# Retimed step, routing and row-scatter schedule, with the standing-weight load for tile pairs moved into a helper

A Trainium2 kernel in raw Bass, reviewed for correctness before it was run.

## The reference

~~~python
import numpy as np
import jax
import jax.numpy as jnp
def _softmax(x, axis=-1):
    return jax.nn.softmax(x, axis=axis)
def _gelu(x):
    return jax.nn.gelu(x, approximate=True)
def _silu(x):
    return jax.nn.silu(x)
def _sigmoid(x):
    return jax.nn.sigmoid(x)
def _layernorm(x, axis=-1, eps=1e-05):
    m = jnp.mean(x, axis=axis, keepdims=True)
    v = jnp.var(x, axis=axis, keepdims=True)
    return (x - m) / jnp.sqrt(v + eps)
def _scatter_add(tgt, idx, src, axis=0):
    return tgt.at[idx].add(src)
def _segment_sum(src, seg, n):
    return jax.ops.segment_sum(src, seg, n)
kernel_name = 'mk_recurrent_d1_jaxref_r8_319757'
def setup_inputs(seed: int=0):
    np.random.seed(seed)
    _w = jnp.asarray
    def _L0_attn_setup():
        import jax, jax.numpy as jnp
        import numpy as np
        D_MODEL = 128
        N_SCALES = 2
        R_MIN, R_MAX = (0.9, 0.999)
        TH_MIN, TH_MAX = (0.01, 1.0)
        B, S, D_IN = (4, 512, 128)
        D_PER = D_MODEL // N_SCALES
        def _scan_op(q_i, q_j):
            a_i, b_i = q_i
            a_j, b_j = q_j
            return (a_i * a_j, a_j * b_i + b_j)
        key = jax.random.key(seed)
        ks = jax.random.split(key, 16)
        scale = 1.0 / np.sqrt(D_IN)
        inp = {'x': jax.random.normal(ks[0], (B, S, D_IN), jnp.float32)}
        k = 1
        for i in range(N_SCALES):
            inp[f'W_re{i}'] = jax.random.normal(ks[k], (D_IN, D_PER), jnp.float32) * scale
            k += 1
            inp[f'b_re{i}'] = jnp.zeros((D_PER,), jnp.float32)
            inp[f'W_im{i}'] = jax.random.normal(ks[k], (D_IN, D_PER), jnp.float32) * scale
            k += 1
            inp[f'b_im{i}'] = jnp.zeros((D_PER,), jnp.float32)
        inp['W_gate'] = jax.random.normal(ks[k], (D_MODEL, D_MODEL), jnp.float32) * (1.0 / np.sqrt(D_MODEL))
        inp['b_gate'] = jnp.zeros((D_MODEL,), jnp.float32)
        return inp
    _L0_attn_in = _L0_attn_setup()
    def _L0_ffn_setup():
        import jax, jax.numpy as jnp
        import numpy as np
        B, T, D = (1, 128, 128)
        E, S, H = (8, 2, 512)
        key = jax.random.key(seed)
        kx, kg, k1, k2, k3 = jax.random.split(key, 5)
        X = jax.random.normal(kx, (B, T, D), jnp.float32)
        Wg = jax.random.normal(kg, (D, E), jnp.float32) * 0.02
        bg = jnp.zeros((E,), jnp.float32)
        W1 = jax.random.normal(k1, (E, D, H), jnp.float32) * 0.02
        W3 = jax.random.normal(k3, (E, D, H), jnp.float32) * 0.02
        W2 = jax.random.normal(k2, (E, H, D), jnp.float32) * 0.02
        return {'X': X, 'Wg': Wg, 'bg': bg, 'W1': W1, 'W2': W2, 'W3': W3}
    _L0_ffn_in = _L0_ffn_setup()
    _d = {'L0_attn_x': _L0_attn_in['x'], 'L0_attn_W_re0': _L0_attn_in['W_re0'], 'L0_attn_b_re0': _L0_attn_in['b_re0'], 'L0_attn_W_im0': _L0_attn_in['W_im0'], 'L0_attn_b_im0': _L0_attn_in['b_im0'], 'L0_attn_W_re1': _L0_attn_in['W_re1'], 'L0_attn_b_re1': _L0_attn_in['b_re1'], 'L0_attn_W_im1': _L0_attn_in['W_im1'], 'L0_attn_b_im1': _L0_attn_in['b_im1'], 'L0_attn_W_gate': _L0_attn_in['W_gate'], 'L0_attn_b_gate': _L0_attn_in['b_gate'], 'L0_ffn_Wg': _L0_ffn_in['Wg'], 'L0_ffn_bg': _L0_ffn_in['bg'], 'L0_ffn_W1': _L0_ffn_in['W1'], 'L0_ffn_W2': _L0_ffn_in['W2'], 'L0_ffn_W3': _L0_ffn_in['W3']}
    _x0 = _d['L0_attn_x']
    _d['L0_attn_x'] = jax.random.normal(jax.random.fold_in(jax.random.key(seed), 1), (16, 256, 128), dtype=_x0.dtype)
    del _x0
    return _d
def reference(L0_attn_x, L0_attn_W_re0, L0_attn_b_re0, L0_attn_W_im0, L0_attn_b_im0, L0_attn_W_re1, L0_attn_b_re1, L0_attn_W_im1, L0_attn_b_im1, L0_attn_W_gate, L0_attn_b_gate, L0_ffn_Wg, L0_ffn_bg, L0_ffn_W1, L0_ffn_W2, L0_ffn_W3):
    def _L0_attn_ref(x, W_re0, b_re0, W_im0, b_im0, W_re1, b_re1, W_im1, b_im1, W_gate, b_gate):
        import jax, jax.numpy as jnp
        import numpy as np
        D_MODEL = 128
        N_SCALES = 2
        R_MIN, R_MAX = (0.9, 0.999)
        TH_MIN, TH_MAX = (0.01, 1.0)
        B, S, D_IN = (4, 512, 128)
        D_PER = D_MODEL // N_SCALES
        def _scan_op(q_i, q_j):
            a_i, b_i = q_i
            a_j, b_j = q_j
            return (a_i * a_j, a_j * b_i + b_j)
        r_vals = np.linspace(R_MAX, R_MIN, N_SCALES)
        th_vals = np.linspace(TH_MIN, TH_MAX, N_SCALES)
        Ws = [(W_re0, b_re0, W_im0, b_im0), (W_re1, b_re1, W_im1, b_im1)]
        h_scales = []
        for i in range(N_SCALES):
            r = float(r_vals[i])
            theta = float(th_vals[i])
            a_c = np.complex64(r * np.exp(1j * theta))
            W_re, b_re, W_im, b_im = Ws[i]
            b = (x @ W_re + b_re + 1j * (x @ W_im + b_im)).astype(jnp.complex64) * (1.0 - r)
            a = jnp.full(b.shape, a_c, dtype=jnp.complex64)
            _, h = jax.lax.associative_scan(_scan_op, (a, b), axis=1)
            h_scales.append(h.real)
        h = jnp.concatenate(h_scales, axis=-1)
        gate = jax.nn.sigmoid(h @ W_gate + b_gate)
        return gate * h
    def _L0_ffn_ref(X, Wg, bg, W1, W2, W3):
        import jax, jax.numpy as jnp
        import numpy as np
        B, T, D = (1, 128, 128)
        E, S, H = (8, 2, 512)
        logits = jnp.einsum('btd,de->bte', X, Wg) + bg
        topv, topi = jax.lax.top_k(logits, S)
        w = jax.nn.softmax(topv, axis=-1)
        xs = X[:, :, None, :] * w[..., None]
        out = X
        for e in range(E):
            h = jax.nn.silu(jnp.einsum('btsd,dh->btsh', xs, W1[e])) * jnp.einsum('btsd,dh->btsh', xs, W3[e])
            y = jnp.einsum('btsh,hd->btsd', h, W2[e])
            mask = (topi == e)[..., None]
            out = out + jnp.where(mask, y, 0.0).sum(axis=2)
        return out
    x = L0_attn_x
    xn = _layernorm(x, axis=-1)
    s = _L0_attn_ref(xn, L0_attn_W_re0, L0_attn_b_re0, L0_attn_W_im0, L0_attn_b_im0, L0_attn_W_re1, L0_attn_b_re1, L0_attn_W_im1, L0_attn_b_im1, L0_attn_W_gate, L0_attn_b_gate)
    g = _silu(_L0_ffn_ref(xn, L0_ffn_Wg, L0_ffn_bg, L0_ffn_W1, L0_ffn_W2, L0_ffn_W3))
    x = x + s * g
    return x
_drawn_inputs = setup_inputs
def setup_inputs(seed=0):
    import zlib
    import numpy as np
    out = dict(_drawn_inputs(seed))
    spreads = {'L0_attn_b_re0': (0.0, 0.8),
     'L0_attn_b_im0': (0.0, 0.8),
     'L0_attn_b_re1': (0.0, 0.8),
     'L0_attn_b_im1': (0.0, 0.8),
     'L0_attn_b_gate': (0.0, 0.8),
     'L0_ffn_bg': (0.0, 0.8)}
    factors = {'L0_attn_W_re0': 8.0,
     'L0_attn_W_im0': 8.0,
     'L0_attn_W_gate': 8.0,
     'L0_ffn_Wg': 8.0,
     'L0_ffn_W1': 8.0,
     'L0_ffn_W2': 8.0,
     'L0_ffn_W3': 8.0}
    for name, (base, spread) in spreads.items():
        noise = np.random.default_rng([zlib.crc32(name.encode()), seed]).standard_normal(out[name].shape)
        drawn = base * np.exp(spread * noise) if base else spread * noise
        out[name] = jnp.asarray(drawn.astype(out[name].dtype))
    for name, factor in factors.items():
        out[name] = (out[name] * factor).astype(out[name].dtype)
    return out
~~~

## The kernel before

This version passed the check below.

Parts that the change does not touch are left out, as marked.

~~~python
from contextlib import ExitStack
import numpy as np
import concourse.bass as bass
import concourse.mybir as mybir
F32 = mybir.dt.float32
F32R = mybir.dt.float32r
BF16 = mybir.dt.bfloat16
I32 = mybir.dt.int32
U32 = mybir.dt.uint32
ALU = mybir.AluOpType
ACT = mybir.ActivationFunctionType
X = mybir.AxisListType.X
P = 128
B, S, D = 16, 256, 128
TOK = B * S
NT = TOK // P
E, K, HID = 8, 2, 512
NC = HID // P
SC = 2
DP = D // SC
UW = 2 * SC * DP
GT = 8
NG = NT // GT
GB = GT // 2
HT4 = GT // 2
ROWS = K * GT
ROW = D + 1
REG = TOK + 2 * P
IDLE = E * REG
CT = 4
CHUNKS = NT // CT
EC = 3 * NC
EW = EC * P
DUMP = K * TOK
EPS = 1e-5
LOWEST = -3.0e38
R_VALS = np.linspace(0.999, 0.9, SC)
TH_VALS = np.linspace(0.01, 1.0, SC)
MOST = K * TOK // P + E - 1
KNOWN = [6] + [GT * (g + 1) for g in range(NG - 1)]
SURE = [-(-(K * P * n - E * (P - 1)) // P) for n in KNOWN]
LONE = len(KNOWN)
FULL = [min(n, 34) for n in SURE]
PAIRS, REST = (MOST - FULL[-1] - (E - 1)) // 2, E - 1
PHASE = [b - a for a, b in zip([0] + FULL, FULL)] + [PAIRS, REST]
WIDTH = [1] * LONE + [2, 1]
OPENS = [sum(PHASE[:g]) for g in range(LONE + 2)]
UNITS = [w for n, w in zip(PHASE, WIDTH) for _ in range(n)]
J = len(UNITS)
TILE = [sum(UNITS[:j]) for j in range(J)]
TILES = sum(UNITS)
TURN, YB = 12, 8
FIRST_PAIR, WEIGHTS = OPENS[LONE], 3
def phase_of(j):
    return max(g for g in range(LONE + 2) if OPENS[g] <= j)
def mixing_tables():
    blocks = np.zeros((P, SC, 2, 2, P), np.float64)
    sums = np.zeros((2, SC, S), np.float64)
    lag = np.arange(P)[None, :] - np.arange(P)[:, None]
    for i in range(SC):
        a = complex(np.complex64(float(R_VALS[i]) * np.exp(1j * float(TH_VALS[i]))))
        powers = float(np.float32(1.0 - float(R_VALS[i]))) * np.exp(np.log(a) * np.arange(S))
        for part, f in enumerate((powers.real, -powers.imag)):
            blocks[:, i, part, 0] = np.where(lag >= 0, f[np.maximum(lag, 0)], 0.0)
            blocks[:, i, part, 1] = f[lag + P]
            sums[part, i] = np.cumsum(f)
    return blocks.reshape(P, -1).astype(np.float32), sums.reshape(2, -1).astype(np.float32)
STEPS = {
    0: (("turn", 0),), 1: (("gate", 0),), 2: (("back", 0),), 3: (("project", 1, 0),), 4: (("project", 1, 2),),
    5: (("tokens", 2, 0),), 6: (("mix", 1, 0), ("tokens", 2, 1)), 7: (("logits", 2), ("mix", 1, 1)),
    9: (("turn", 1),), 10: (("places", 2), ("gate", 1)), 11: (("back", 1),), 12: (("count", 2),),
    13: (("project", 2, 0),), 14: (("project", 2, 2),), 15: (("mix", 2, 0),), 16: (("tokens", 3, 0),),
    17: (("mix", 2, 1), ("tokens", 3, 1)), 18: (("logits", 3),), 20: (("turn", 2),), 21: (("places", 3), ("gate", 2)),
    22: (("back", 2),), 23: (("count", 3),), 24: (("project", 3, 0),), 25: (("project", 3, 2),),
    27: (("mix", 3, 0),), 28: (("mix", 3, 1),), 30: (("turn", 3),), 31: (("gate", 3),), 32: (("back", 3),),
}
STATS_AT = {2: 0, 3: 10}
NORM_AT = {2: 4, 3: 14}
ROUTE_AT = {2: 8, 3: 19}
ROWS_AT = {2: 11, 3: 22}
SCATTER_AT = {2: 12, 3: 23}
PLAN_AT = {1: 1, 2: 4, 3: 14, 4: 25, 5: 31}
REST_AT = {0: 0, 1: 3, 2: 7, 3: 18, 4: 29}
ROWS_EACH, SCATTER_EACH, EACH = 2, 2, 2
HALF, EARLY = ROWS // 2, K * KNOWN[0]
ROUTE_STEPS, PLAN_STEPS, REST_STEPS = 20, 16, 6
CHOSEN, PAUSE = 17, 14
Y_EARLY = 3
WARM, FILL = 52, 7
SPLIT, LAID = (0, 1, 2, 4, 3, 6), (5, 7)
PLACE = (0, 1, 2, 3, 0, 1, 2, 0)
X_LOAD_AT, XN_STORE_AT = {2: 2, 3: 9}, {2: 9, 3: 18}
TAIL_AT = {52: 0, 53: 1, 54: 2, 55: 3}
DVE_ADDS, POOL_ADDS = {0: 1, 3: 5}, 2
SUMS = sorted([*DVE_ADDS.values(), POOL_ADDS])
def steps_after(t):
    return STEPS.get(t, ())
def sent_down(j):
    if UNITS[j] == 1:
        return [j - 1] if j and UNITS[j - 1] == 2 else [j - 2] if j > 1 and UNITS[j - 2] == 1 else []
    return [j - 2, j - 1] if UNITS[j - 1] == 1 else [j - 1]
def build(nc, x, w_re0, b_re0, w_im0, b_im0, w_re1, b_re1, w_im1, b_im1, w_gate, b_gate,
          w_g, b_g, w1, w2, w3, mix, mix_sums, out):
    rows_dram = nc.dram_tensor("rows_dram", (IDLE + 2 * P, ROW), F32).ap()
    y_dram = nc.dram_tensor("y_dram", (K * TOK, D), F32).ap()
    xn_dram = nc.dram_tensor("xn_dram", (TOK, D), F32).ap()
    x_tiles = x.rearrange("b (h p) d -> p (b h) d", p=P)
    out_tiles = out.rearrange("b (h p) d -> p (b h) d", p=P)
    xn_tiles = xn_dram.rearrange("(p n) d -> p n d", p=P)
    y_tiles = y_dram.rearrange("(s p n) d -> p s n d", p=P, s=K)
    w_proj, b_proj = (w_re0, w_im0, w_re1, w_im1), (b_re0, b_im0, b_re1, b_im1)
    ctx = ExitStack()
    with ctx:
        def sb(name, shape, dt):
            return ctx.enter_context(nc.sbuf_tensor(name, shape, dt))
        def sem(name):
            return ctx.enter_context(nc.semaphore(name))
        ew = sb("ew", [P, E * EC, 2, P], F32R)
        pair = ew[:].rearrange("p c s d -> p (c s d)")[:, 0:K * NT * D].bitcast(F32).rearrange(
            "p (s n d) -> p s n d", s=K, d=D)
        stage = sb("stage", [P, 2 * EW], F32)
        silu = stage[:, 0:2 * HID].rearrange("p (k w) -> p k w", k=2)
        hid = stage[:, 2 * HID:4 * HID].rearrange("p (k w) -> p k w", k=2)
        y = stage[:, 4 * HID:6 * HID].rearrange("p (k d) -> p k d", d=D)
        pair_sum = stage[:, 0:4 * HID].rearrange("p (k w) -> p k w", w=HID)
        WB = 4
# ... lines 127 to 145 left out
        PW = UW + E
# ... lines 147 to 149 left out
        gbias, g_bias = sb("gbias", [P, 1], F32), sb("g_bias", [P, E], F32)
        mix_hi_lo = sb("mix", [P, 2, SC * 4 * P], F32R)
        mix_hi, mix_lo = mix_hi_lo[:, 0], mix_hi_lo[:, 1]
        h_bias = sb("h_bias", [P, 2, D], F32)
        tables = gated[:].rearrange("p i d -> p (i d)")
        ew_raw = [stage[:, 0:EW], stage[:, EW:2 * EW], tables[:, NT * D - EW:],
                  early[:, 2 * GT:4 * GT].rearrange("p i d -> p (i d)")[:, 0:EW]]
        ones, tables = tables[:, 0:P], tables[:, P:]
        mix_raw, tables = tables[:, 0:SC * 4 * P], tables[:, SC * 4 * P:]
# ... lines 159 to 168 left out
        NW = 2 * NC * 2 * P
# ... lines 170 to 181 left out
        NMAX = max(PHASE)
# ... lines 183 to 196 left out
        banks = [ctx.enter_context(nc.psum_tensor(f"bank{i}", [P, 512], F32)) for i in range(8)]
# ... lines 198 to 206 left out
        PAIRS = (2, 3, 0, 1)
# ... lines 208 to 247 left out
        N_CONSTS = 8
        PARTS = len(TAIL_AT)
        PART = NT // PARTS
# ... lines 251 to 267 left out
        def hidden(j, half):
            t = TILE[j] + half
            if UNITS[j] == 2:
                return hid_t[:, t % 4], hid_t_lo[:, t % 4]
            return hid_t[:, t % 2], hid_t[:, 2 + t % 2]
        def row_turn(j):
            return sum(TILE[i] % TURN == TILE[j] % TURN for i in range(j))
        def loaded(eng, first, n, most):
            return nc.values_load_multi_w_load_instructions(
                plan[0:1, first:first + n], engines=[eng], min_val=0, max_val=most,
                skip_runtime_bounds_check_because="the plan is clamped to this range on the chip")[1]
        def sent_by(q, n):
            return sent_late if q == 0 and n >= EARLY else sent[q][n // HALF]
        def half_sent(eng, q, half):
            late = ROWS - EARLY if q == 0 and half else 0
            eng.wait_ge(sent[q][half], 16 * (HALF - late))
            if late:
                eng.wait_ge(sent_late, 16 * late)
# ... lines 286 to 292 left out
        def _(sp):
            def normed(q):
                for half in range(2):
                    sp.wait_ge(xn_done[half], HT4 * (q + 1))
            def tokens(q):
                if q > 1:
                    normed(q - 1 if q > 2 else 0)
                    sp.wait_ge(w_lo_done, SPLIT.index(3) + 1)
                first = 0 if q else HT4
                sp.dma_start(x_of[q][:, first:], x_tiles[:, q * GT + first:(q + 1) * GT, :]
                             ).then_inc(x_in[q % 2], 16)
            def weights(e):
# ... lines 305 to 307 left out
                if e >= WB:
                    sp.wait_ge(w_lo_done, SPLIT.index(max(d for d in range(e) if PLACE[d] == k)) + 1)
                for m, w in enumerate((w1, w3)):
                    sp.dma_start(ew_raw[k][:, m * HID:(m + 1) * HID], w[e]).then_inc(w_in[k], 16)
                sp.dma_start(ew_raw[k][:, 2 * HID:EW].rearrange("p (c d) -> p c d", c=NC),
                             w2[e].rearrange("(c p) d -> p c d", p=P)).then_inc(w_in[k], 16)
            def store_normed(q):
                normed(q)
                sp.dma_start(xn_tiles[:, q * GT:(q + 1) * GT, :], xn[q % 2]).then_inc(xn_out[q % 2], 16)
            sp.dma_start(x_in_sb[:, 0:HT4], x_tiles[:, 0:HT4, :]).then_inc(x_first, 16)
            tokens(0)
            sp.dma_start(g_bias[:], b_g.partition_broadcast(P)).then_inc(consts_in, 16)
            tokens(1)
            weights(0)
            sp.dma_start(sums, mix_sums).then_inc(consts_in, 16)
            for n, b in enumerate(b_proj):
                sp.dma_start(pbias[n % 2:n % 2 + 1, (n // 2) * DP:(n // 2 + 1) * DP],
                             b.unsqueeze(0)).then_inc(consts_in, 16)
            sp.dma_start(gate_raw, w_gate).then_inc(consts_in, 16)
            sp.dma_start(gbias_raw, b_gate.unsqueeze(1)).then_inc(consts_in, 16)
            for e in range(1, 4):
                weights(e)
            store_normed(0)
            weights(4)
            store_normed(1)
            for e in range(5, E):
                weights(e)
            def tiles_at(start, n):
                return rows_dram[bass.ds(start, n * P), :].rearrange("(t p) w -> p t w", p=P)
            pad_rows = pad_row[:].unsqueeze(1).broadcast_to([P, 2, ROW])
            def rows_sent(g):
                if g > LONE:
                    sp.wait_ge(planned, 2 * (g + 1) + 1)
                    return
                if g == LONE:
                    sp.wait_ge(filled, 1)
                    sp.wait_ge(made, 5)
                    sp.dma_start(tiles_at(IDLE, 2), pad_rows).then_inc(pad_out, 16)
                    sp.wait_ge(planned, 2 * LONE + 3)
                    for start in loaded(mybir.EngineType.SP, 2 * J, E, IDLE - 2 * P):
                        sp.dma_start(tiles_at(start, 2), pad_rows).then_inc(pad_out, 16)
                    sp.wait_ge(pad_out, 16 * (E + 1))
                sp.wait_ge(planned, 2 * (g + 1))
                if g == 0:
                    sp.wait_ge(sent[0][0], 16 * HALF)
                    sp.wait_ge(sent[0][1], 16 * (EARLY - HALF))
                else:
                    for half in range(2):
                        half_sent(sp, g - 1, half)
            def load_tail(part):
                n = slice(part * PART, (part + 1) * PART)
                if part == 0:
                    for k in range(2):
                        sp.wait_ge(xn_out[k], 16 * (NG // 2))
                    sp.wait_ge(row_done, ROWS * NG)
                    sp.wait_ge(gated_done, 2 * NG)
                    sp.wait_ge(c_ready, TILE[OPENS[LONE + 1]])
                sp.dma_start(x_all[:, n, :], x_tiles[:, n, :]).then_inc(tail_in, 16)
                sp.dma_start(xn_all[:, n, :], xn_tiles[:, n, :]).then_inc(tail_in, 16)
            starts = []
            for j in range(J):
                for q in (q for q, at in XN_STORE_AT.items() if at == j):
                    store_normed(q)
                for q in (q for q, at in X_LOAD_AT.items() if at == j):
                    tokens(q)
                if j in TAIL_AT:
                    load_tail(TAIL_AT[j])
                if j in OPENS:
                    rows_sent(phase_of(j))
                starts += loaded(mybir.EngineType.SP, j, 1, IDLE)
                k, n = TILE[j] % TURN, UNITS[j]
                if TILE[j] >= TURN:
                    for i in range(n):
                        sp.wait_ge(y_out[k + i], TILE[j] // TURN * 16)
                sp.dma_start(row[:, k:k + n], tiles_at(starts[j], n)).then_inc(row_in[k], 16)
                if n == 2:
                    p = j - FIRST_PAIR
                    if p == 0:
                        sp.wait_ge(gate_ready, 2 * NG)
                    if p >= WEIGHTS:
                        sp.wait_ge(c_ready, TILE[j - WEIGHTS] + 2)
                    col = loaded(mybir.EngineType.SP, J + j, 1, (E - 1) * 2 * EW)[0]
                    sp.dma_start(standing[p % WEIGHTS].bitcast(F32), flat[:, bass.ds(col, NW)].bitcast(F32)
                                 ).then_inc(standing_in[p % WEIGHTS], 16)
            all_results_out(sp)
            for c in range(CHUNKS):
                load_results(sp, c, 0)
            for c in range(CHUNKS):
                sp.wait_ge(res_done, c + 1)
                sp.dma_start(out_tiles[:, c * CT:(c + 1) * CT, :], gated[:, c * CT:(c + 1) * CT, :]
                             ).then_inc(stored, 16)
            sp.wait_ge(stored, 16 * CHUNKS)
        @block.gpsimd
        def _(pool):
            pool.memset(ones, 1.0).then_inc(filled, 1)
            pool.memset(half_power[:], -0.5).then_inc(filled, 1)
            pool.wait_ge(filled, 2)
            pool.affine_select(out=ident[:], in_=ones, compare_op=ALU.is_equal, fill=0.0, base=0,
                               pattern=[[-1, P]], channel_multiplier=1).then_inc(made, 1)
            def inverse_deviation(q):
                pool.wait_ge(var_done, q + 1)
                if q:
                    for half in range(2):
                        pool.wait_ge(xn_done[half], HT4 * q)
                pool.tensor_tensor(rstd[:], var_eps[:], half_power[:], ALU.pow).then_inc(rstd_done, 1)
            def row_ids(q, half):
                n = half * HALF
                if q:
                    half_sent(pool, q - 1, half)
                pool.iota(rows[:, n:n + HALF, D].bitcast(U32), [[1, GT // 2], [TOK, K]], base=q * GT + n // K,
                          channel_multiplier=NT).then_inc(ids_done, 1)
            def scatter_row(q, n):
                i, slot = n // K, n % K
                if n == 0:
                    pool.wait_ge(idx_done, q + 1)
                if n % HALF == 0:
                    pool.wait_ge(ids_done, 2 * q + n // HALF + 1)
                pool.wait_ge(row_done, q * ROWS + n + 1)
                at = slot * GT + i
                pool.indirect_dma_start(
                    out=rows_dram[:, :],
                    out_offset=bass.IndirectOffsetOnAxis(ap=slot_row[:, q % 2, at:at + 1], axis=0),
                    in_=rows[:, n], in_offset=None).then_inc(sent_by(q, n), 16)
            def scatter_result(j):
                pool.wait_ge(y_done, j + 1)
                for t in range(TILE[j], TILE[j] + UNITS[j]):
                    k = t % TURN
                    pool.indirect_dma_start(
                        out=y_dram[:, :],
                        out_offset=bass.IndirectOffsetOnAxis(ap=row[:, k, D:ROW].bitcast(U32), axis=0),
                        in_=y[:, t % YB], in_offset=None,
                        bounds_check=DUMP - 1, oob_is_err=False).then_inc(y_out[k], 16)
            inverse_deviation(0)
            pool.memset(ones_bf[:], 1.0).then_inc(filled, 1)
            pool.memset(keep_sum[:], 1.0).then_inc(filled, 1)
# ... lines 443 to 445 left out
                      allow_small_or_imprecise_dtypes=True).then_inc(made, 1)
            pool.iota(region[:], [[REG, E]], base=0, channel_multiplier=0,
                      allow_small_or_imprecise_dtypes=True).then_inc(made, 1)
            pool.wait_ge(filled, 6)
            pool.affine_select(out=before[:], in_=ones_bf[:], compare_op=ALU.is_gt, fill=0.0, base=0,
                               pattern=[[1, P]], channel_multiplier=-1).then_inc(made, 1)
            pool.iota(pad_row[:, D:ROW].bitcast(U32), [[0, 1]], base=DUMP, channel_multiplier=1).then_inc(made, 1)
            pool.memset(keep_sum[:, :, 0:1], 0.0).then_inc(made, 1)
            pool.iota(steps[:], [[1, NMAX]], base=0, channel_multiplier=0,
                      allow_small_or_imprecise_dtypes=True).then_inc(made, 1)
            pool.memset(used[:], 0.0).then_inc(made, 1)
            pool.memset(hop[:], float(REG)).then_inc(made, 1)
            pool.memset(base[:], 0.0).then_inc(made, 1)
            pool.memset(extra[:, 0:E - 1], float(P - 1)).then_inc(made, 1)
            pool.memset(extra[:, E - 1:], float(2 * P - 1)).then_inc(made, 1)
            pool.memset(spare[:, 0:E - 1], 0.0).then_inc(made, 1)
            pool.memset(spare[:, E - 1:], 1.0).then_inc(made, 1)
            row_ids(0, 0)
            row_ids(0, 1)
            inverse_deviation(1)
            for q in range(2):
                for n in range(ROWS):
                    if q and n % HALF == 0:
                        row_ids(q, n // HALF)
                    scatter_row(q, n)
                    if q and n == HALF - 1:
                        inverse_deviation(2)
                    if q and n in range(ROWS - 2 * Y_EARLY + 1, ROWS, 2):
                        scatter_result((n - ROWS + 2 * Y_EARLY) // 2)
            for j in range(J + 1):
                for t in range(TILE[j], TILE[j] + UNITS[j]) if j < J else ():
                    for q, at in SCATTER_AT.items():
                        for n in range(max(0, (t - at) * SCATTER_EACH), min(ROWS, (t - at + 1) * SCATTER_EACH)):
                            if n % HALF == 0:
                                row_ids(q, n // HALF)
                            scatter_row(q, n)
                    for q, at in STATS_AT.items():
                        if t == at + 2 and q > 2:
                            inverse_deviation(q)
                for d in sent_down(j) if j < J else (J - 2, J - 1):
                    if d >= Y_EARLY:
                        scatter_result(d)
            pool.wait_ge(pair_in[POOL_ADDS], 32)
            pool.tensor_tensor(sum_of(POOL_ADDS), chunk_of(pair[:, 0], POOL_ADDS), chunk_of(pair[:, 1], POOL_ADDS),
                               ALU.add).then_inc(pool_sum_done, 1)
        @block.scalar
        def _(act):
            for n, w in enumerate(w_proj):
                act.dma_start(proj_raw[:, n * DP:(n + 1) * DP], w).then_inc(proj_in, 16)
            act.dma_start(proj_raw[:, UW:PW], w_g).then_inc(proj_in, 16)
            act.preload_act_table(ACT.Silu)
            act.dma_start(mix_raw, mix).then_inc(mix_in, 16)
            act.wait_ge(proj_in, 16 * 5)
            act.activation(route_hi_lo[:, 0:E], proj_raw[:, UW:PW], ACT.Copy).then_inc(split_hi, 1)
            act.activation(proj_hi[:], proj_raw[:, 0:UW], ACT.Copy).then_inc(split_hi, 1)
            def weights_hi(e):
                act.wait_ge(w_in[PLACE[e]], 48 * (PLACE[:e].count(PLACE[e]) + 1))
                act.activation(ew[:, e * EC:(e + 1) * EC, 0], ew_raw[PLACE[e]].rearrange("p (c d) -> p c d", c=EC),
                               ACT.Copy).then_inc(w_hi_done, 1)
            def weights_laid(e):
                for m in range(3):
                    act.wait_ge(lay_ready, 3 * LAID.index(e) + m + 1)
                    at = e * EC + m * NC
                    act.activation(ew[:, at:at + NC, 1], laid_bank(e, m)[:].rearrange("p (c d) -> p c d", c=NC),
                                   ACT.Copy).then_inc(w_laid, 1)
            def normed(q, half):
                act.wait_ge(nmr_done, q + 1)
                if q > 1 and half == 0:
                    act.wait_ge(xn_out[q % 2], q // 2 * 16)
                for i in range(half * HT4, (half + 1) * HT4):
                    act.activation(xn[q % 2][:, i], x_of[q][:, i], ACT.Identity, bias=nmr[:, i:i + 1],
                                   scale=rstd[:, i:i + 1]).then_inc(xn_done[half], 1)
            def tokens_hi(q, half):
                act.wait_ge(xt_ready, q * 2 + half + 1)
                act.activation(xt_hi[:, half], xt_bank[q][half][:], ACT.Copy).then_inc(xt_hi_done, 1)
            def projection_hi(q, first):
                for n in range(first, first + 2):
                    act.wait_ge(u_ready, q * NC + n + 1)
                    p = PAIRS[n]
# ... lines 525 to 530 left out
            def gate_tanh(q):
                for half in range(2):
                    act.wait_ge(gate_ready, q * 2 + half + 1)
                    if q == 0:
                        act.wait_ge(split_lo, 4)
# ... lines 536 to 538 left out
            def turning_weight(q):
                act.wait_ge(gap_done, q + 1)
                act.activation(turn_w[:], gap[:], ACT.Tanh, scale=0.5).then_inc(turn_w_done, 1)
            def weighted_rows(q, first, end):
                if first == 0:
                    act.wait_ge(weight_done, q * 2 + 2)
                for n in range(first, end):
                    if q and n % HALF == 0:
                        half_sent(act, q - 1, n // HALF)
                    i, slot = n // K, n % K
                    act.activation(rows[:, n, 0:D], xn[q % 2][:, i], ACT.Copy,
# ... lines 550 to 568 left out
            normed(1, 0)
            weighted_rows(0, 0, 4)
            normed(1, 1)
            biases()
            weighted_rows(0, 4, 8)
            projection_hi(0, 0)
            tokens_hi(1, 0)
            tokens_hi(1, 1)
            weights_hi(2)
            weighted_rows(0, 8, ROWS)
            weights_hi(4)
            projection_hi(0, 2)
            weights_hi(3)
            turning_weight(1)
            weights_hi(6)
            weighted_rows(1, 0, HALF)
            weights_laid(5)
            weights_laid(7)
            def after_step(name, q, *part):
                if name == "tokens":
                    tokens_hi(q, *part)
                elif name == "project":
                    projection_hi(q, *part)
                elif name == "turn":
                    h_hi(q)
                elif name == "gate":
                    gate_tanh(q)
            def row_hi(j):
                n = UNITS[j] * P
                act.wait_ge(rt_ready, j + 1)
                act.activation(rt_hi[:, 0:n], rt_bank[:, 0:n], ACT.Copy).then_inc(rt_hi_done, 1)
            def silu_of(t, bank):
                act.wait_ge(a_ready, t + 1)
                if t >= 2:
                    act.wait_ge(hid_done, t - 1)
                act.activation(silu[:, t % 2], bank[:], ACT.Silu).then_inc(silu_done, 1)
            def hidden_hi(j):
                for half in range(UNITS[j]):
                    t = TILE[j] + half
                    if UNITS[j] == 2:
                        if j == FIRST_PAIR and half == 0:
                            act.wait_ge(y_ready, j)
                        act.wait_ge(hid_done, t + 1)
                    else:
                        act.wait_ge(hidt_ready, UNITS[:j + 1].count(1))
                    act.activation(hidden(j, half)[0], (bank_of(j, half) if UNITS[j] == 2 else turned_bank(j))[:],
                                   ACT.Copy).then_inc(hidt_hi_done, 1)
            def spread(t):
                if t == 0:
                    weighted_rows(1, HALF, ROWS)
                for q, at in ROUTE_AT.items():
                    if t == at + 1:
                        turning_weight(q)
                for q, at in NORM_AT.items():
                    if at <= t < at + 2:
                        normed(q, t - at)
                for q, at in ROWS_AT.items():
                    if at <= t < at + ROWS // ROWS_EACH:
                        weighted_rows(q, (t - at) * ROWS_EACH, (t - at + 1) * ROWS_EACH)
            row_hi(0)
            for j in range(J):
                t, alone = TILE[j], j and UNITS[j - 1] == 1
                for step in steps_after(t - 1):
                    after_step(*step)
                silu_of(t, turning(j)[0])
                if UNITS[j] == 2:
                    if alone:
                        hidden_hi(j - 1)
                    spread(t)
                    for step in steps_after(t):
                        after_step(*step)
                    silu_of(t + 1, turning(j)[1])
                    row_hi(j + 1)
                    hidden_hi(j)
                    spread(t + 1)
                else:
                    if j + 1 < J:
                        row_hi(j + 1)
                    if alone:
                        hidden_hi(j - 1)
# ... lines 649 to 657 left out
        def _(dve):
            def statistics(q, first, end):
                for i in range(first, end):
                    if i == (0 if q else HT4):
                        dve.wait_ge(x_in[q % 2], q // 2 * 16 + 16)
# ... lines 663 to 683 left out
            def weights_hi(e):
                dve.wait_ge(w_in[PLACE[e]], 48 * (PLACE[:e].count(PLACE[e]) + 1))
                dve.tensor_copy(ew[:, e * EC:(e + 1) * EC, 0], ew_raw[PLACE[e]].rearrange("p (c d) -> p c d", c=EC)
                                ).then_inc(w_hi_laid, 1)
            def tokens_lo(q, half):
                dve.wait_ge(xt_hi_done, q * 2 + half + 1)
                dve.tensor_tensor(xt_lo[:, half], xt_bank[q][half][:], xt_hi[:, half].bitcast(F32),
                                  ALU.subtract).then_inc(xt_lo_done, 1)
            def projection_lo(q, first):
                for n in range(first, first + 2):
                    dve.wait_ge(u_hi_done, q * NC + n + 1)
                    p = PAIRS[n]
# ... lines 696 to 726 left out
            def routing(q, n):
# ... lines 728 to 765 left out
                elif n == 15:
                    dve.sem_inc(prefix_done, 1)
                    dve.wait_ge(turn_w_done, q + 1)
                    if q:
                        dve.wait_ge(row_done, q * ROWS)
                    chain(dve.tensor_scalar(weight[:, 0], turn_w[:], -0.5, 0.5, ALU.mult, ALU.add))
                elif n == 16:
# ... lines 773 to 796 left out
            def planning_step(g, n):
# ... lines 798 to 850 left out
                elif n == 13:
                    dve.tensor_scalar(plan[:, at:at + units], plan_g[:, 0:units], base[:], float(IDLE),
                                      ALU.add, ALU.min).then_inc(planned, 1)
                elif n == 14:
                    dve.tensor_scalar(plan[:, J + at:J + at + units], plan_f[:, 1, 0:units], float(E - 1),
                                      float(2 * EW), ALU.min, ALU.mult).then_inc(planned, 1)
                elif g == LONE:
                    dve.tensor_tensor(plan[:, 2 * J:], count, region[0:1, :], ALU.add).then_inc(planned, 1)
            def plan_rest(g, n):
                if n == 0:
# ... lines 861 to 963 left out
            def multiplied(t, bank, to):
                dve.wait_ge(silu_done, t + 1)
                dve.wait_ge(c_ready, t + 1)
                dve.tensor_tensor(to, bank[:], silu[:, t % 2], ALU.mult).then_inc(hid_done, 1)
            def hidden_lo(j):
# ... lines 969 to 1039 left out
        def _(pe):
            def product(to, lhs, rhs, first=True, last=True):
                (a_hi, a_lo), (b_hi, b_lo) = lhs, rhs
                pe.matmul(to, a_hi, b_hi, start=first, stop=False, skip_group_check=True)
# ... lines 1044 to 1055 left out
            def group_logits(q):
# ... lines 1057 to 1069 left out
                mm.then_inc(logits_ready, 1)
            def places(q):
                pe.wait_ge(prefix_done, q + 1)
                if q == 0:
# ... lines 1074 to 1079 left out
            def count_rows(q):
                pe.wait_ge(carry_done, q + 1)
                pe.matmul(count_at[q + 1], ones_bf[:], mask[:, :, 0], start=True, stop=True, skip_group_check=True
                          ).then_inc(count_ready, 1)
            def projection(q, first):
                if q == 0:
                    pe.wait_ge(split_lo, 2)
# ... lines 1087 to 1125 left out
            def h_t(q):
                pe.wait_ge(h_done, q * 2 + 2)
                for half in range(2):
                    for i in range(HT4):
                        t = pe.transpose(ht_bank[half][:, i * P:(i + 1) * P], h[:, half * HT4 + i], ident[:])
                    t.then_inc(ht_ready, 1)
            def gate(q):
                if q == 0:
                    pe.wait_ge(split_lo, 4)
                for half in range(2):
                    pe.wait_ge(ht_lo_done, q * 2 + half + 1)
                    product(gate_bank[half][:], (gate_hi[:], gate_lo[:]), (ht_hi[:, half], ht_lo[:, half])
                            ).then_inc(gate_ready, 1)
            def tanh_back(q):
                for half in range(2):
# ... lines 1141 to 1202 left out
            def transpose_row(j):
                pe.wait_ge(row_in[TILE[j] % TURN], 16 * row_turn(j) + 16)
                if j:
                    pe.wait_ge(rt_lo_done, j)
# ... lines 1207 to 1210 left out
                mm.then_inc(rt_ready, 1)
            def chunks(col, c):
                w = flat[:, bass.ds(col + 2 * c * P, 2 * NC * P)].rearrange("p (c s d) -> p c s d", s=2, d=P)
                return w[:, :, 0], w[:, :, 1]
            def second_bank_free(j):
                if j and UNITS[j - 1] == 1:
                    pe.wait_ge(hid_done, TILE[j])
                elif j:
                    pe.wait_ge(hidt_lo_done, TILE[j] - 1)
            def up(j, col):
                a_bank = turning(j)[0]
                if j:
                    pe.wait_ge(silu_done, TILE[j])
                for c, bank, ready in ((0, a_bank, a_ready), (NC, banks[1], c_ready)):
                    if c:
# ... lines 1226 to 1230 left out
                    pe.matmul(to, rt_hi[:, 0:P], lo, start=False, stop=True).then_inc(ready, 1)
            def up_turned(w, first, bank):
                for i in range(2):
                    hi, lo = (w[:, (2 * (first + i) + s) * P:(2 * (first + i) + s + 1) * P] for s in range(2))
# ... lines 1235 to 1239 left out
            def up_half(j, half):
# ... lines 1241 to 1243 left out
                if half == 0:
                    pe.wait_ge(standing_in[p % WEIGHTS], p // WEIGHTS * 16 + 16)
                    pe.wait_ge(silu_done, t)
                    up_turned(w, 0, first).then_inc(a_ready, 1)
                    second_bank_free(j)
                    up_turned(w, NC, banks[1]).then_inc(c_ready, 1)
                else:
                    if j > FIRST_PAIR:
                        pe.wait_ge(hidt_lo_done, t)
                    up_turned(w, 2, third).then_inc(a_ready, 1)
                    pe.wait_ge(silu_done, t + 1)
                    up_turned(w, NC + 2, first).then_inc(c_ready, 1)
            def transpose_hidden(j):
                t, bank = TILE[j], turned_bank(j)
                pe.wait_ge(hid_done, t + 1)
                pe.wait_ge(hidt_lo_done, t)
                if j == FIRST_PAIR - 1:
                    pe.wait_ge(idx_done, NG)
                    pe.wait_ge(count_seen, NG + 1)
                for c in range(NC):
                    mm = pe.transpose(bank[:, c * P:(c + 1) * P], hid[:, t % 2, c * P:(c + 1) * P], ident[:])
                mm.then_inc(hidt_ready, 1)
            def down(j, col):
                n = UNITS[j]
                pe.wait_ge(hidt_lo_done, TILE[j] + n)
                if j:
                    pe.wait_ge(y_done, j - 1 if j >= FIRST_PAIR else j)
                w = [flat[:, bass.ds(col + 2 * (2 * NC + c) * P, 2 * P)] for c in range(NC)]
                for i in range(n):
# ... lines 1273 to 1281 left out
            transpose_row(0)
            pe.wait_ge(w_lo_done, E - len(LAID))
            pe.wait_ge(w_laid, 3 * len(LAID))
            columns = []
            def column(j):
# ... lines 1287 to 1315 left out
            down(J - 1, columns[J - 1])
            def lay(values, c, first=False, last=False):
                return pe.matmul(banks[c][:], ident[:], values, start=first, stop=last, skip_group_check=True)
            pe.wait_ge(y_done, J)
            pe.wait_ge(gated_done, 2 * NG)
            pe.wait_ge(tail_in, 32 * PARTS)
            for c in range(CHUNKS):
# ... lines 1323 to 1334 left out
_INS = ["L0_attn_x", "L0_attn_W_re0", "L0_attn_b_re0", "L0_attn_W_im0", "L0_attn_b_im0", "L0_attn_W_re1",
        "L0_attn_b_re1", "L0_attn_W_im1", "L0_attn_b_im1", "L0_attn_W_gate", "L0_attn_b_gate", "L0_ffn_Wg",
        "L0_ffn_bg", "L0_ffn_W1", "L0_ffn_W2", "L0_ffn_W3"]
def kernel(**inputs):
# ... lines 1339 to 1344 left out
    args = [nc.dram_tensor(name, a.shape, mybir.dt.from_np(a.dtype), kind="ExternalInput").ap()
            for name, a in arrays.items()]
    args.append(nc.dram_tensor("out", (B, S, D), F32, kind="ExternalOutput").ap())
# ... lines 1348 to 1351 left out
~~~

## The change

The change pulls the last two token groups' work forward by a tile or two. It replaces the fixed two-rows-per-tile rates with per-tile tables, `ROWS_MADE` and `ROWS_SENT`, so that the weighted rows and their scatters spread more evenly over the tiles. The second half of group 1's scatters moves into the main tile loop, and results go out only in that loop. The standing-weight load for a pair becomes a helper, `stand(j)`, so that the first pair's load can be placed apart from the row loads of the later pairs.

~~~diff
--- before.py
+++ after.py
@@ -67,33 +67,37 @@
     return blocks.reshape(P, -1).astype(np.float32), sums.reshape(2, -1).astype(np.float32)
 STEPS = {
     0: (("turn", 0),), 1: (("gate", 0),), 2: (("back", 0),), 3: (("project", 1, 0),), 4: (("project", 1, 2),),
     5: (("tokens", 2, 0),), 6: (("mix", 1, 0), ("tokens", 2, 1)), 7: (("logits", 2), ("mix", 1, 1)),
-    9: (("turn", 1),), 10: (("places", 2), ("gate", 1)), 11: (("back", 1),), 12: (("count", 2),),
-    13: (("project", 2, 0),), 14: (("project", 2, 2),), 15: (("mix", 2, 0),), 16: (("tokens", 3, 0),),
-    17: (("mix", 2, 1), ("tokens", 3, 1)), 18: (("logits", 3),), 20: (("turn", 2),), 21: (("places", 3), ("gate", 2)),
-    22: (("back", 2),), 23: (("count", 3),), 24: (("project", 3, 0),), 25: (("project", 3, 2),),
-    27: (("mix", 3, 0),), 28: (("mix", 3, 1),), 30: (("turn", 3),), 31: (("gate", 3),), 32: (("back", 3),),
+    9: (("turn", 1),), 10: (("places", 2), ("gate", 1)), 11: (("back", 1),), 12: (("count", 2), ("project", 2, 0)),
+    13: (("project", 2, 2),), 14: (("tokens", 3, 0),), 15: (("mix", 2, 0), ("tokens", 3, 1)), 16: (("logits", 3),),
+    17: (("mix", 2, 1),), 19: (("places", 3), ("turn", 2)), 20: (("gate", 2),), 21: (("count", 3), ("back", 2)),
+    22: (("project", 3, 0),), 23: (("project", 3, 2),), 25: (("mix", 3, 0),), 26: (("mix", 3, 1),),
+    28: (("turn", 3),), 29: (("gate", 3),), 30: (("back", 3),),
 }
-STATS_AT = {2: 0, 3: 10}
-NORM_AT = {2: 4, 3: 14}
-ROUTE_AT = {2: 8, 3: 19}
-ROWS_AT = {2: 11, 3: 22}
-SCATTER_AT = {2: 12, 3: 23}
-PLAN_AT = {1: 1, 2: 4, 3: 14, 4: 25, 5: 31}
-REST_AT = {0: 0, 1: 3, 2: 7, 3: 18, 4: 29}
-ROWS_EACH, SCATTER_EACH, EACH = 2, 2, 2
+STATS_AT = {2: 0, 3: 8}
+NORM_AT = {2: 4, 3: 12}
+ROUTE_AT = {2: 8, 3: 17}
+ROWS_MADE = {1: (0, (8,)), 2: (11, (2,) * 8), 3: (21, (2, 1, 2, 1, 2, 2, 1, 2, 2, 1))}
+ROWS_SENT = {1: (0, (2, 1, 1, 1, 1, 1, 1)), 2: (12, (2, 1, 2, 1, 2, 2, 1, 2, 2, 1)),
+             3: (22, (2, 1, 2, 1, 2, 2, 1, 2, 2, 1))}
+PLAN_AT = {1: 1, 2: 4, 3: 13, 4: 25, 5: 31}
+REST_AT = {0: 0, 1: 3, 2: 7, 3: 15, 4: 29}
+EACH = 2
 HALF, EARLY = ROWS // 2, K * KNOWN[0]
 ROUTE_STEPS, PLAN_STEPS, REST_STEPS = 20, 16, 6
 CHOSEN, PAUSE = 17, 14
-Y_EARLY = 3
 WARM, FILL = 52, 7
 SPLIT, LAID = (0, 1, 2, 4, 3, 6), (5, 7)
 PLACE = (0, 1, 2, 3, 0, 1, 2, 0)
 X_LOAD_AT, XN_STORE_AT = {2: 2, 3: 9}, {2: 9, 3: 18}
 TAIL_AT = {52: 0, 53: 1, 54: 2, 55: 3}
 DVE_ADDS, POOL_ADDS = {0: 1, 3: 5}, 2
 SUMS = sorted([*DVE_ADDS.values(), POOL_ADDS])
+def share(table, q, t):
+    at, counts = table[q]
+    first = (K * GT // 2 if q == 1 else 0) + sum(counts[:max(t - at, 0)])
+    return range(first, first + (counts[t - at] if 0 <= t - at < len(counts) else 0))
 def steps_after(t):
     return STEPS.get(t, ())
 def sent_down(j):
     if UNITS[j] == 1:
@@ -334,8 +338,17 @@
                 weights(e)
             def tiles_at(start, n):
                 return rows_dram[bass.ds(start, n * P), :].rearrange("(t p) w -> p t w", p=P)
             pad_rows = pad_row[:].unsqueeze(1).broadcast_to([P, 2, ROW])
+            def stand(j):
+                p = j - FIRST_PAIR
+                if p == 0:
+                    sp.wait_ge(gate_ready, 2 * NG)
+                if p >= WEIGHTS:
+                    sp.wait_ge(c_ready, TILE[j - WEIGHTS] + 2)
+                col = loaded(mybir.EngineType.SP, J + j, 1, (E - 1) * 2 * EW)[0]
+                sp.dma_start(standing[p % WEIGHTS].bitcast(F32), flat[:, bass.ds(col, NW)].bitcast(F32)
+                             ).then_inc(standing_in[p % WEIGHTS], 16)
             def rows_sent(g):
                 if g > LONE:
                     sp.wait_ge(planned, 2 * (g + 1) + 1)
                     return
@@ -379,17 +392,10 @@
                 if TILE[j] >= TURN:
                     for i in range(n):
                         sp.wait_ge(y_out[k + i], TILE[j] // TURN * 16)
                 sp.dma_start(row[:, k:k + n], tiles_at(starts[j], n)).then_inc(row_in[k], 16)
-                if n == 2:
-                    p = j - FIRST_PAIR
-                    if p == 0:
-                        sp.wait_ge(gate_ready, 2 * NG)
-                    if p >= WEIGHTS:
-                        sp.wait_ge(c_ready, TILE[j - WEIGHTS] + 2)
-                    col = loaded(mybir.EngineType.SP, J + j, 1, (E - 1) * 2 * EW)[0]
-                    sp.dma_start(standing[p % WEIGHTS].bitcast(F32), flat[:, bass.ds(col, NW)].bitcast(F32)
-                                 ).then_inc(standing_in[p % WEIGHTS], 16)
+                if n == 2 and j > FIRST_PAIR:
+                    stand(j)
             all_results_out(sp)
             for c in range(CHUNKS):
                 load_results(sp, c, 0)
             for c in range(CHUNKS):
@@ -463,29 +469,25 @@
             row_ids(0, 0)
             row_ids(0, 1)
             inverse_deviation(1)
             for q in range(2):
-                for n in range(ROWS):
-                    if q and n % HALF == 0:
-                        row_ids(q, n // HALF)
+                if q:
+                    row_ids(q, 0)
+                for n in range(HALF if q else ROWS):
                     scatter_row(q, n)
-                    if q and n == HALF - 1:
-                        inverse_deviation(2)
-                    if q and n in range(ROWS - 2 * Y_EARLY + 1, ROWS, 2):
-                        scatter_result((n - ROWS + 2 * Y_EARLY) // 2)
+            inverse_deviation(2)
             for j in range(J + 1):
                 for t in range(TILE[j], TILE[j] + UNITS[j]) if j < J else ():
-                    for q, at in SCATTER_AT.items():
-                        for n in range(max(0, (t - at) * SCATTER_EACH), min(ROWS, (t - at + 1) * SCATTER_EACH)):
+                    for q in ROWS_SENT:
+                        for n in share(ROWS_SENT, q, t):
                             if n % HALF == 0:
                                 row_ids(q, n // HALF)
                             scatter_row(q, n)
                     for q, at in STATS_AT.items():
                         if t == at + 2 and q > 2:
                             inverse_deviation(q)
                 for d in sent_down(j) if j < J else (J - 2, J - 1):
-                    if d >= Y_EARLY:
-                        scatter_result(d)
+                    scatter_result(d)
             pool.wait_ge(pair_in[POOL_ADDS], 32)
             pool.tensor_tensor(sum_of(POOL_ADDS), chunk_of(pair[:, 0], POOL_ADDS), chunk_of(pair[:, 1], POOL_ADDS),
                                ALU.add).then_inc(pool_sum_done, 1)
         @block.scalar
@@ -613,19 +615,18 @@
                         act.wait_ge(hidt_ready, UNITS[:j + 1].count(1))
                     act.activation(hidden(j, half)[0], (bank_of(j, half) if UNITS[j] == 2 else turned_bank(j))[:],
                                    ACT.Copy).then_inc(hidt_hi_done, 1)
             def spread(t):
-                if t == 0:
-                    weighted_rows(1, HALF, ROWS)
                 for q, at in ROUTE_AT.items():
                     if t == at + 1:
                         turning_weight(q)
                 for q, at in NORM_AT.items():
                     if at <= t < at + 2:
                         normed(q, t - at)
-                for q, at in ROWS_AT.items():
-                    if at <= t < at + ROWS // ROWS_EACH:
-                        weighted_rows(q, (t - at) * ROWS_EACH, (t - at + 1) * ROWS_EACH)
+                for q in ROWS_MADE:
+                    made_here = share(ROWS_MADE, q, t)
+                    if made_here:
+                        weighted_rows(q, made_here.start, made_here.stop)
             row_hi(0)
             for j in range(J):
                 t, alone = TILE[j], j and UNITS[j - 1] == 1
                 for step in steps_after(t - 1):
~~~

## The check

The check is the build for the chip, then a run in the instruction-level simulator with its race detector on. The run must end, and the outputs must be finite and agree with the reference within bounds. The ways it can end:

A. it passes
B. a data race: two accesses to the same memory (SBUF, PSUM or DRAM) that nothing orders, a PSUM bank conflict among them
C. a semaphore race: a wait that different increments can meet, or an increment or clear that is not ordered with a wait and can change what the wait sees
D. deadlock or hang: instructions wait on each other for ever, whether the build finds the cycle, the simulator stops, or the run times out
E. NaN or inf turns up in an output or on the way
F. wrong values: finite, but they differ from the reference by more than the check allows
G. a read of memory that was never written or still holds another tile's data, or an access out of bounds
H. the build refuses the kernel: no space, an operand or instruction that the hardware rules do not allow, or a check of the builder such as low-precision accumulation
I. the chip stops the program with an error

## The review, before the run

**Standing weights, the riskiest place.** The numbers come from the tables:
- `FULL` is [5, 9, 25, 34], `PHASE` is [5, 4, 16, 9, 15, 7] and `FIRST_PAIR` is 34.
- Pairs are j = 34..48, and `TILE[34]` is 34.

The old SP loop issued the weight load for every j with `n == 2`. The new loop says `if n == 2 and j > FIRST_PAIR: stand(j)`. The helper keeps an `if p == 0` branch, so a separate `stand(FIRST_PAIR)` was expected, but no call appears in any hunk. The hunk offsets (+4, +13, +6, +2) agree with the lines shown, so no hunk is hidden between them. The unchanged text cannot call a helper that did not exist before.

Consumer: for p = 0, `up_half(34, 0)` on PE runs `pe.wait_ge(standing_in[p % WEIGHTS], p // WEIGHTS * 16 + 16)`, which is `standing_in[0] >= 16`. Producers of `standing_in[0]` are p = 0, 3, 6, and so on:
- p = 0 is never issued.
- p = 1 and p = 2 increment slots 1 and 2.
- p = 3 (j = 37) first runs `sp.wait_ge(c_ready, TILE[j - WEIGHTS] + 2)`, which is `c_ready >= 36`.

Lone tiles 0..33 raise `c_ready` to 34. The next two increments come from `up_half(34, 0)` and `up_half(34, 1)`, both behind the PE wait. PE waits for SP's fourth pair load, and SP waits for PE's first pair. ACT, DVE and Pool then stall on `a_ready`, `c_ready` and `y_done`. PE cannot slip through and read an unwritten `standing[0]`, because the semaphore stays at 0.

**Lost `gate_ready` wait.** The p = 0 branch also held SP until `gate_ready >= 2 * NG`. For p = 1 and 2 an order remains. ACT's `gate_tanh(3)` follows step 29, before the last `weighted_rows(3, ...)` at t = 30. That row's scatter must finish before `half_sent(sp, 3, half)` in `rows_sent(LONE)`. No earlier race follows from this.

**Row tables.**
- `ROWS_MADE`: group 1 gives rows 8..15 at t = 0, group 2 gives eight twos, and group 3's ten counts sum to 16.
- `ROWS_SENT`: group 1 has 2+6 = 8 starting at 8; groups 2 and 3 sum to 16. Every row goes out once, in order.
- `row_ids(1, 1)` fires at n = 8 and the later halves at n = 0 and 8, so `ids_done` counts hold.

**Scatter progress.** Group 1 ends at t = 6, needed by `rows_sent(2)` at j = 9. Group 2 ends at t = 21, needed at j = 25. Group 3 ends at t = 31, needed at j = 34. Results that Pool must send before those points come from tiles already computed, so there is no cycle here.

**Results.** `sent_down` covers 0..31 up to j = 33, then 32 and 33 at j = 34, each pair, and the rest, with the last two at J. Dropping `Y_EARLY` neither loses nor repeats one.

**Statistics and norms.** `STATS_AT[3] = 8` needs the x load SP issues at its own j = 9. That load waits on `normed(2)`, done by ACT at t = 5, so it can arrive. `inverse_deviation(3)` and the norm keep offsets of 2 and 4.

**Step order and PSUM banks.** `project(2, 2)` still precedes `tokens(3, 0)`. The new tokens, mix and logits order for group 3 copies the one used for group 2. `places(3)` now precedes `turn(2)`, and `count(3)` precedes `back(2)`. Their bank maps are in omitted lines, so a bank race there is the main alternative.

**Numerics and shapes.** No arithmetic, dtype or tile shape changes.

The place that deserves least trust is the guard `j > FIRST_PAIR` together with PE's wait on `standing_in[0]`.

A 3%, B 6%, C 2%, D 85%, E 0%, F 1%, G 2%, H 1%, I 0%.

Forecast: D.

## The result

The version deadlocked.

~~~text
DeadlockException: Deadlock detected!
simulate(): machine quiescent with 5 timeline(s) still parked — deadlock:
  core 0 I-1324: parked on SemWait { wait: SyncWait { sync_type: semaphore, id: 210, ant_name: Some("y_done"), wait_mode: sem_ge_imm, wait_value: Some(33), wait_reg: None }, receive_overhead_ns: 8 }
  core 0 I-1950: parked on SemWait { wait: SyncWait { sync_type: semaphore, id: 202, ant_name: Some("a_ready"), wait_mode: sem_ge_imm, wait_value: Some(35), wait_reg: None }, receive_overhead_ns: 4 }
  core 0 I-3224: parked on SemWait { wait: SyncWait { sync_type: semaphore, id: 203, ant_name: Some("silu_done"), wait_mode: sem_ge_imm, wait_value: Some(35), wait_reg: None }, receive_overhead_ns: 11 }
  core 0 I-543: parked on SemWait { wait: SyncWait { sync_type: semaphore, id: 204, ant_name: Some("c_ready"), wait_mode: sem_ge_imm, wait_value: Some(36), wait_reg: None }, receive_overhead_ns: 0 }
  core 0 I-6739: parked on SemWait { wait: SyncWait { sync_type: semaphore, id: 172, ant_name: Some("standing_in0"), wait_mode: sem_ge_imm, wait_value: Some(16), wait_reg: None }, receive_overhead_ns: 12 }
  Core 0: PE waits for SP, SP waits for PE.
  Core 0: PE is stuck at I-6739 (EventSemaphore, just before kernel.py:1237): standing_in0 (Sem172) is 0 and must be >= 16. SP I-549 (DMACopy, kernel.py:349) would add 16, but comes 2 instructions after I-543, where SP is stuck; 3 more instructions would add to it.
  Core 0: SP is stuck at I-543 (TensorLoad, kernel.py:280): c_ready (Sem204) is 34 and must be >= 36. PE I-6752 (Matmult, kernel.py:1239) would add 1, but comes 12 instructions after I-6739, where PE is stuck; 36 more instructions would add to it.
  Core 0: DVE is stuck at I-3224 (EventSemaphore, just before kernel.py:968): silu_done (Sem203) is 34 and must be >= 35. ACT I-1951 (Activation, kernel.py:606) would add 1, but comes 1 instruction after I-1950, where ACT is stuck; 36 more instructions would add to it.
  Core 0: PL is stuck at I-1324 (RegisterMove, just before kernel.py:441): y_done (Sem210) is 32 and must be >= 33. DVE I-3235 (TensorReduce, kernel.py:982) would add 1, but comes 7 instructions after I-3224, where DVE is stuck; 23 more instructions would add to it.
  Core 0: ACT is stuck at I-1950 (EventSemaphore, just before kernel.py:606): a_ready (Sem202) is 34 and must be >= 35. PE I-6745 (Matmult, kernel.py:1239) would add 1, but comes 6 instructions after I-6739, where PE is stuck; 36 more instructions would add to it.
~~~

## The repair

A later version passed the same check. Against the failing version:

~~~diff
--- before.py
+++ after.py
@@ -354,18 +354,19 @@
                     return
                 if g == LONE:
                     sp.wait_ge(filled, 1)
                     sp.wait_ge(made, 5)
                     sp.dma_start(tiles_at(IDLE, 2), pad_rows).then_inc(pad_out, 16)
                     sp.wait_ge(planned, 2 * LONE + 3)
                     for start in loaded(mybir.EngineType.SP, 2 * J, E, IDLE - 2 * P):
                         sp.dma_start(tiles_at(start, 2), pad_rows).then_inc(pad_out, 16)
                     sp.wait_ge(pad_out, 16 * (E + 1))
+                    stand(FIRST_PAIR)
                 sp.wait_ge(planned, 2 * (g + 1))
                 if g == 0:
                     sp.wait_ge(sent[0][0], 16 * HALF)
                     sp.wait_ge(sent[0][1], 16 * (EARLY - HALF))
                 else:
                     for half in range(2):
                         half_sent(sp, g - 1, half)
             def load_tail(part):
                 n = slice(part * PART, (part + 1) * PART)
~~~

## Why

**The fault.** The change moves the standing-weight load out of the SP loop into `stand(j)`. The loop now says `if n == 2 and j > FIRST_PAIR:`. Before, it said `if n == 2:`, which included the first pair. No line of the failing version calls `stand(FIRST_PAIR)`, so the `p == 0` branch inside the helper is dead code and one DMA is gone.

**Arithmetic.** `PHASE` is [5, 4, 16, 9, 15, 7], so `FIRST_PAIR` is 34, the 15 pairs are j = 34..48, and `TILE[34]` is 34. Slot 0 of `standing_in` belongs to p = 0, 3, 6, 9 and 12, which is five loads. Without p = 0 there are four. The tool counts the same: I-549 "would add 16", and "3 more instructions would add to it".

**Order of events.**
- On PE, the code order in `up_half(34, 0)` is the wait `pe.wait_ge(standing_in[p % WEIGHTS], p // WEIGHTS * 16 + 16)`, which is `standing_in[0] >= 16`, and then the products that raise `a_ready` and `c_ready`. PE parks at I-6739 with the semaphore at 0. Its next `c_ready` increment, I-6752, comes 12 instructions later.
- On SP, `stand(35)` and `stand(36)` fill slots 1 and 2 without a `c_ready` wait. `stand(37)` is p = 3. Its code order is `sp.wait_ge(c_ready, TILE[j - WEIGHTS] + 2)`, which is `c_ready >= 36`, and then the DMA into slot 0. SP parks at I-543, and the DMA I-549 comes 2 instructions later.
- The 34 lone tiles leave `c_ready` at 34. The 35th and 36th increments come from the two halves of the first pair, behind PE's wait.

PE therefore waits for an SP load, and SP waits for PE's products.

**The other engines.** All three follow from this.
- ACT needs `a_ready >= 35`, from PE.
- DVE needs `silu_done >= 35`, from ACT.
- Pool's `scatter_result(32)` needs `y_done >= 33`, which DVE raises 7 instructions after its own stall.

**The repair.** One line, `stand(FIRST_PAIR)`, is added in the `g == LONE` branch of `rows_sent`, which SP runs once, at j = 34. It restores the fifth slot-0 load, so PE's wait for 16 is met by the load meant for it, and the thresholds up to 80 (p = 12) have five loads behind them. It also restores SP's `gate_ready >= 2 * NG` wait, which in SP's code as shown stands only in the `p == 0` branch.

The line stands after `sp.wait_ge(planned, 2 * LONE + 3)`. That is 11, and two increments per phase plus one extra for `LONE` make 11 through phase 4, so the plan entry it reads has been written. The load now comes before the scatter waits and the row load of j = 34, earlier than in the version before the change.

This cures the fault. Loosening a threshold would not. If SP had no `c_ready` wait, PE would take p = 3's weights for the first pair (not run).

**What has nothing to do with it.** `ROWS_MADE`, `ROWS_SENT`, `STEPS`, the other timing tables and the removal of `Y_EARLY` stay as they were in the repair, and that version passed.

**Not settled.** The runs do not show whether the new schedule is faster. Putting `if n == 2:` back is a second possible repair, not run.

## On a chip

It would hang a chip as well: each engine has its own instruction stream, the missing increments stand behind the waits in these streams, and the two semaphore waits can never be met in any timing. This rests on the code and on the Trainium skill's "Debugging Trainium Hangs", which names an unsatisfiable set of semaphore waits as a usual cause of a kernel-level hang and describes the execution timeout that follows; no chip run is shown.

## The review in hindsight

The review was right in both letter and cause. The deciding step was to treat the new guard as a change in the set of loads issued: "p = 0 is never issued." It then checked that no hunk hid a call, listed the producers of slot 0, and worked out that p = 3 needs `c_ready >= 36` while the lone tiles give only 34. The tool reports exactly those values.

That arithmetic also separated D from G. The review noted that PE cannot read an unwritten `standing[0]`, because its semaphore stays at 0.

One small slip: it wrote that ACT, DVE and Pool stall "on `a_ready`, `c_ready` and `y_done`". DVE parks on `silu_done`, because `multiplied` has `dve.wait_ge(silu_done, t + 1)` before its `c_ready` wait. The first unmet wait in code order is the one to name. The verdict does not depend on it.

The 6% for a bank race was left open because the bank maps stand in omitted lines. The repaired version passed with the same step order, so that suspicion is closed as far as this check goes.

## What to carry to other kernels

When a loop body moves into a helper and the loop's guard is narrowed, list the trips issued before and after, and find the call that takes over each dropped trip. A special case left inside the helper, such as `if p == 0`, with no caller that reaches it is a clear sign of a lost trip.

For a rotating buffer, count the increments of each slot's semaphore against its largest wait. Then check whether the slot's next filler itself waits on the consumer of the missing load; if it does, one lost load is a deadlock.
